# A change to a kernel

A Trainium2 kernel in Tile. Each change is traced through the code before it is run; then its result is given, and at the end why.

## The inputs

The reference program's inputs, by name, type and shape:

~~~text
L0_attn_x: float32 [8, 512, 256]
L0_attn_qkv_w: float32 [768, 256]
L0_attn_qkv_b: float32 [768]
L0_attn_w1w: float32 [64, 256]
L0_attn_w2w: float32 [64, 256]
L0_attn_r1w: float32 [64, 256]
L0_attn_r2w: float32 [64, 256]
L0_attn_memv_w: float32 [256, 256]
L0_attn_memv_b: float32 [256]
L0_attn_memg_w: float32 [16, 256]
L0_attn_memg_b: float32 [16]
L0_attn_mem_scale: float32 [16]
L0_attn_iter_mix: float32 []
L0_attn_out_w: float32 [256, 256]
L0_attn_out_b: float32 [256]
L0_attn_decay_logits: float32 [16]
L0_ffn_w1: float32 [4, 256, 1024]
L0_ffn_b1: float32 [4, 1024]
L0_ffn_w2: float32 [4, 1024, 256]
L0_ffn_b2: float32 [4, 256]
L0_ffn_wr: float32 [256, 4]
L0_ffn_br: float32 [4]
~~~

## The kernel

This version passes the check below. Parts that the changes do not touch are left out, as marked.

~~~python
from contextlib import ExitStack
import concourse.bass as bass
import concourse.tile as tile
from concourse import mybir
from concourse._compat import with_exitstack
from concourse.bass_types import dram_disjoint_views
from concourse.masks import make_identity
F32 = mybir.dt.float32
F32R = mybir.dt.float32r
BF16 = mybir.dt.bfloat16
I32 = mybir.dt.int32
AF = mybir.ActivationFunctionType
ALU = mybir.AluOpType
AX = mybir.AxisListType
PSUM = bass.MemoryType.PSUM
DRAM = bass.MemoryType.DRAM
P = 128
B, T, D, H, DH = 8, 512, 256, 16, 16
NC = T // P
KD = D // P
E, HID = 4, 1024
KH = HID // P
NL = 6
# ... lines 24 to 28 left out
NST = 4
ROW = 3 * DH
MAXROW = P - 2
VW = 32
GT = 256
ZONE = B * T + GT
# ... lines 35 to 41 stand in the diff
R_G, R_S, R_R, R_A, R_N = 0, 16, 32, 36, 37
L_W1, L_R1, L_W2, L_R2, L_G, L_U, L_N = 0, 96, 192, 288, 384, 400, 496
def f32(ap):
    return ap.bitcast(F32)
@with_exitstack
def tile_plucker_attention_moe(
    ctx: ExitStack,
    tc: tile.TileContext,
    x: bass.AP,
    wqk: bass.AP,
    wv: bass.AP,
    wm: bass.AP,
    wl: bass.AP,
    wo: bass.AP,
    qkb: bass.AP,
# ... lines 57 to 68 left out
):
    nc = tc.nc
    ET = mybir.EngineType
    keep = ctx.enter_context(tc.tile_pool(name="keep", bufs=1))
# ... lines 73 to 76 left out
    dram = ctx.enter_context(tc.tile_pool(name="dram", bufs=1, space=DRAM))
    lists = nc.dram_tensor("lists", (IDLE + GT, RW), F32, kind="Internal").ap()
    ways = dram_disjoint_views(lists, 2 * B * NC + E + 1)
    acc = nc.dram_tensor("acc", (B * T + GT, D), F32, kind="Internal").ap()
    bgd = dram.tile([E, P, 2, KH], F32, name="bgd")
# ... lines 82 to 86 left out
    with ExitStack() as sa:
        cons = sa.enter_context(tc.tile_pool(name="cons", bufs=1))
        sp_ = ExitStack()
        early = sp_.enter_context(tc.tile_pool(name="early", bufs=1, side="right"))
        px = sa.enter_context(tc.tile_pool(name="px", bufs=4))
        q1 = sa.enter_context(tc.tile_pool(name="q1", bufs=1))
        q2 = sa.enter_context(tc.tile_pool(name="q2", bufs=2))
# ... lines 94 to 101 left out
        ps_s = sa.enter_context(tc.tile_pool(name="ps_s", bufs=2, space=PSUM))
        ps_t = sa.enter_context(tc.tile_pool(name="ps_t", bufs=2, space=PSUM))
        ps_o = sa.enter_context(tc.tile_pool(name="ps_o", bufs=1, space=PSUM))
        def mm(name):
            return ps_mm.tile([P, 512], F32, tag="mm", name=name)
        xs = {}
        su = ExitStack()
        p1 = p2 = su.enter_context(tc.tile_pool(name="su", bufs=2, side="right"))
        def load_x(b):
            xs[b] = px.tile([P, NC, RW], F32, tag="x", name=f"x{b}")
            nc.sync.dma_start(
                out=xs[b][:, :, :D], in_=x[b * T : (b + 1) * T, :].rearrange("(c p) d -> p c d", p=P)
            )
        def by_rows(src):
            return src.rearrange("(k p) m -> p k m", p=P)
        def split_weight(src, n, name, eng, st=None, pool=early):
# ... lines 118 to 139 left out
        wps = mm("wps")
# ... lines 141 to 149 left out
        wo_s = split_weight(None, D, "wo", nc.vector, wof, cons)
        wr_sb = cons.tile([P, KD, E], F32, name="wr_sb")
        nc.sync.dma_start(out=wr_sb, in_=wr.rearrange("(k p) m -> p k m", p=P))
        b1g = keep.tile([P, E, 2, KH], F32, name="b1g")
        nc.sync.dma_start(out=b1g[:, :, 0, :], in_=b1.rearrange("p (e k) -> p e k", e=E))
# ... lines 155 to 160 stand in the diff
        causal = cons.tile([P, T], BF16, name="causal")
        nc.gpsimd.memset(causal, 0.0)
        nc.gpsimd.affine_select(
            out=causal[:, T - P :],
            in_=causal[:, T - P :],
            compare_op=ALU.is_ge,
            fill=-BIG,
            base=0,
            pattern=[[-1, P]],
            channel_multiplier=1,
# ... lines 171 to 179 stand in the diff
            base=0,
# ... lines 181 to 188 stand in the diff
        nc.gpsimd.memset(lower, 0.0)
        for e in range(1, E):
            nc.gpsimd.memset(lower[:, e, 0:e], 1.0)
        at_ = (tops, tops, mid, mid)
# ... lines 193 to 197 left out
        vps = [at_[2 * i].tile([P, NC, H, VW], F32, name=f"vp{i}") for i in range(2)]
# ... lines 199 to 201 left out
        mbr = early.tile([2, D], F32R, name="mbr")
        mbs = p1.tile([1, 2, D], F32R, name="mbs")
# ... lines 204 to 236 left out
        base = cons.tile([H, 2], F32, name="base")
# ... lines 238 to 244 left out
        for i in range(2):
# ... lines 246 to 259 left out
            for c in range(NC):
                at = (i * NC + c) * H
# ... lines 262 to 265 left out
        def three(ps, lhs, rhs, more=False):
# ... lines 267 to 276 left out
        p1, p2 = q1, q2
        e1 = sp_.enter_context(tc.tile_pool(name="e1", bufs=1, side="right"))
        e2 = sp_.enter_context(tc.tile_pool(name="e2", bufs=2, side="right"))
        pm = sp_.enter_context(tc.tile_pool(name="pm", bufs=4, side="right"))
        mems, scrs, xsps, vals = {}, {}, {}, {}
        def stack(b, g):
            at = (4 * b + g) % NST
# ... lines 284 to 300 left out
        def chain(fs, n=1):
            def one(i):
                fs[i]()
                if i + 1 < len(fs):
                    later(lambda: one(i + 1), n)
            later(lambda: one(0), n)
        def project(b):
            xb = xs[b][:, :, :D]
            xsp = xsps[b] = e1.tile([P, 2, KD, T], F32R, tag="xsp", name=f"xsp{b}")
            for cc in range(NC // 2):
# ... lines 311 to 317 left out
                def post(cc=cc, tp=tp):
                    cols = slice(cc * 2 * P, (cc + 1) * 2 * P)
                    tpv = tp.rearrange("p (k t) -> p k t", k=KD)
                    nc.scalar.copy(xsp[:, 0, :, cols], tpv)
                    def rest():
                        nc.vector.tensor_tensor(
                            xsp[:, 1, :, cols], tpv, f32(xsp[:, 0, :, cols]), ALU.subtract
                        )
                    return rest
                yield post
            for half in range(2):
                for m in (half, 2 + half):
# ... lines 330 to 335 left out
                    def post(m=m, ps=ps):
                        sp = e2.tile([P, 2, T], F32R, tag="qksp", name=f"qksp{b}_{m}")
                        bias = qkb_sb[:, m : m + 1]
                        nc.scalar.activation(sp[:, 0, :], ps, AF.Identity, bias=bias)
                        nc.scalar.activation(f32(sp[:, 1, :]), ps, AF.Identity, bias=bias)
                        scr = scrs[b, m] = dr.tile(
                            [8, ROW, T], F32, tag=f"scr{m}", name=f"scr{b}_{m}"
                        )
                        def rest():
                            nc.gpsimd.tensor_tensor(
                                sp[:, 1, :], f32(sp[:, 1, :]), f32(sp[:, 0, :]), ALU.subtract
                            )
                            for i, a in enumerate((0, 0, 1) if m < 2 else (0, 1, 0)):
                                nc.sync.dma_start(
                                    out=scr[:, i * DH : (i + 1) * DH, :], in_=f32(sp[:, a, :])
                                )
                        return rest
                    yield post
        def lines(b):
            xsp = xsps[b]
            pl = e1.tile([P, NC, L_N], F32, tag="pl", name=f"pl{b}")
            for c in range(NC):
# ... lines 358 to 363 left out
                def post(c=c, ps=ps):
                    nc.scalar.copy(pl[:, c, L_R1:], ps[:, : L_N - L_R1])
                    if c < NC - 1:
                        return
                    nc.gpsimd.memset(pl[0:1, 0, L_W1:L_R1], 0.0)
                    nc.sync.dma_start(
                        out=pl[1:P, :, L_W1:L_R1], in_=pl[0 : P - 1, :, L_U:]
                    )
                    nc.sync.dma_start(
                        out=pl[0:1, 1:NC, L_W1:L_R1], in_=pl[P - 1 : P, 0 : NC - 1, L_U:]
                    )
                    arg = vals[b, "arg"] = e2.tile([P, 2, NC, H], F32, tag="arg", name=f"arg{b}")
                    later(
                        lambda: nc.vector.tensor_tensor(
                            arg[:, 1], pl[:, :, L_G:L_U],
                            rowb[:, R_G : R_G + H].unsqueeze(1).to_broadcast([P, NC, H]), ALU.add,
                        ),
                        2,
                    )
                vals[b, "pl"] = pl
                yield post
        def remember(b):
            pl = vals.pop((b, "pl"))
            a1 = pl[:, :, L_W1:L_W2].rearrange("p c (g n) -> p c g n", n=6)
            a2 = pl[:, :, L_W2:L_G].rearrange("p c (g n) -> p c g n", n=6)
            G = 2 * H
            t1 = e1.tile([P, NC, G, NL], F32, tag="t1", name=f"t1_{b}")
            t2 = e1.tile([P, NC, G, NL], F32, tag="t2", name=f"t2_{b}")
# ... lines 392 to 405 left out
            pool.tensor_tensor(
                t2[:, :, :, 3:6], a1[:, :, :, 3:6], a2[:, :, :, 2:5], ALU.mult
            )
            yield
            lw = e1.tile([P, NC, H, NL], F32, tag="lw", name=f"lw{b}")
            lr = e1.tile([P, NC, H, NL], F32, tag="lr", name=f"lr{b}")
            pool.tensor_tensor(lw, t1[:, :, :H, :], t2[:, :, :H, :], ALU.subtract)
            yield
            for lo, hi in ((0, 3), (3, 0)):
                pool.tensor_tensor(
                    lr[:, :, :, lo : lo + 3],
                    t1[:, :, H:, hi : hi + 3],
                    t2[:, :, H:, hi : hi + 3],
                    ALU.subtract,
# ... lines 420 to 431 stand in the diff
                    lambda: nc.vector.tensor_reduce(rn[:, 1, :], sqs[1], AX.X, ALU.add),
                    lambda: nc.vector.tensor_scalar(rn, rn, 1e-24, None, ALU.max),
                    lambda: nc.vector.reciprocal(rn, rn),
                ]
            )
            yield
            full = [P, NC, H, NL]
            sw = e1.tile([P, NC, H], F32, tag="sw", name=f"sw{b}")
# ... lines 440 to 500 stand in the diff
            each = [P, NC, H]
            sg = e1.tile(each, F32, tag="sg", name=f"sg{b}")
            gated = e2.tile([P, NC], F32, tag="gated", name=f"gated{b}")
            nc.vector.tensor_scalar(mix, lr, al[:, 1:2], None, ALU.mult)
            chain(
                [
                    lambda: nc.vector.scalar_tensor_tensor(
                        mix.rearrange(flat), rdm.rearrange(flat), al[:, 0:1], mix.rearrange(flat),
                        ALU.mult, ALU.add,
                    ),
                    lambda: pool.tensor_tensor(mix, mix, rdm, ALU.mult),
# ... lines 512 to 544 left out
        def values(b):
            xsp = xsps.pop(b)
            vp = vps[b % 2]
            for c in range(NC):
# ... lines 549 to 556 left out
                def post(c=c, ps=ps):
                    nc.scalar.copy(
                        vp[:, c, :, 0:DH], ps[:, :D].rearrange("p (h d) -> p h d", d=DH)
                    )
                    mems[b, c] = pm.tile([P, D], F32, tag="mem", name=f"mem{b}_{c}")
                    nc.scalar.copy(mems[b, c], ps[:, D:])
                    at = xs[b][:, c, :D]
                    nc.gpsimd.tensor_tensor(at, at, cvec, ALU.add)
                yield post
        lows = {}
        def scores(b, h):
            at, p, r = (4 * b + h // 4) % NST, h % 4 // 2, h % 2
# ... lines 569 to 590 left out
        def greatest(b, g):
            at = (4 * b + g) % NST
# ... lines 593 to 601 left out
            def post():
                lt = p2.tile([32, P], F32R, tag="lt", name=f"lt{b}_{g}")
                nc.scalar.copy(lt, tp[:32, :P])
                nc.sync.dma_start(
                    out=f32(qst[at][MAXROW:]).rearrange("s i j t -> s (i j t)"), in_=f32(lt)
                )
# ... lines 608 to 612 left out
        def weigh(b, g):
            at = (4 * b + g) % NST
            pts = {}
            def bank(i, heads):
# ... lines 617 to 635 left out
                if (i, heads) in ((0, (3,)), (1, (3,)), (2, (1, 3))):
                    for _, at0 in SHARE[i]:
                        diag = pts[i][:, :, at0 : at0 + P]
                        nc.gpsimd.affine_select(
                            out=diag, in_=diag, compare_op=ALU.is_ge, fill=0.0,
                            base=0, pattern=[[0, 4], [1, P]], channel_multiplier=-1,
# ... lines 642 to 644 left out
                    outs[b, g, "ps"] = ps_o.tile([P, T], F32, tag="o", name=f"o{b}_{g}")
# ... lines 646 to 664 left out
            def turn(c):
                tp = mm(f"otp{b}_{c}")
                for g in range(4):
                    nc.tensor.transpose(
                        tp[:, g * P : (g + 1) * P], outs[b, g][:, c * P : (c + 1) * P], ident
                    )
                def after():
                    tv = tp.rearrange("p (h w) -> p h w", w=VW)
                    rr = p2.tile([P, H, 1], F32, tag="rr", name=f"rr{b}_{c}")
                    nc.vector.reciprocal(rr, tv[:, :, DH : DH + 1])
                    so[c] = p2.tile([P, D], F32, tag="so", name=f"so{b}_{c}")
                    nc.vector.tensor_tensor(
                        so[c].rearrange("p (h d) -> p h d", h=H), tv[:, :, :DH],
                        rr.to_broadcast([P, H, DH]), ALU.mult,
                    )
                return after
# ... lines 681 to 714 left out
                        sq = p1.tile([P, D], BF16, tag="sq", name=f"sqy{b}_{i}")
# ... lines 716 to 747 left out
        def route(b):
            row = xs[b]
# ... lines 750 to 789 left out
            def choose():
# ... lines 791 to 796 left out
                nc.gpsimd.iota(
                    row[:, :, R_ID : R_ID + 1].bitcast(I32), pattern=[[P, NC], [0, 1]],
                    base=b * T, channel_multiplier=1,
# ... lines 800 to 824 left out
            def gates2():
                nc.vector.reciprocal(top, top)
                got = row[:, :, R_GATE : R_GATE + E]
# ... lines 828 to 843 left out
            at = p2.tile([P, 2, NC], I32, tag="at", name=f"at{b}")
            def places():
                place = p2.tile(few, F32, tag="place", name=f"place{b}")
# ... lines 847 to 852 left out
                for k in range(2):
# ... lines 854 to 857 left out
                    nc.vector.tensor_reduce(atf[:, k, :], mine, AX.X, ALU.add)
                nc.vector.tensor_copy(at, atf)
            yield places
            for c in range(NC):
                for k in range(2):
                    nc.gpsimd.indirect_dma_start(
                        out=ways[(b * NC + c) * 2 + k],
                        out_offset=bass.IndirectOffsetOnAxis(ap=at[:, k, c : c + 1], axis=0),
                        in_=row[:, c, :],
                        in_offset=None,
                    )
                    yield
        w2r, csum = [], []
        def expert_weights(pool, raws):
# ... lines 872 to 922 stand in the diff
            lo, hi = ((0, LEAD), (LEAD, G))[i]
            n = hi - lo
# ... lines 925 to 931 stand in the diff
            until = small([P, E + 1], "until")
            past = small([P, n, E], "past")
            ge = small([P, n], "ge")
            skip = small([P, E], "skip")
            row0 = small([P, n], "row0")
            reg = small([P, 2, n], "reg", I32)
            pick = small([P, n, E], "pick")
            tables[i] = (lo, reg, pick)
# ... lines 940 to 951 stand in the diff
                )
                v.tensor_reduce(groups, full, AX.X, ALU.add)
            def cut():
                if i == 1:
                    v.tensor_tensor(groups, groups, used[:, :E], ALU.subtract)
# ... lines 957 to 993 left out
        TG = GT // P
        view = "(c p) d -> p c d"
        def idle_rows():
            idle = late["idle"]
# ... lines 998 to 1000 left out
            for e in range(E):
# ... lines 1002 to 1005 left out
                nc.sync.dma_start(
                    out=ways[2 * B * NC + e][bass.ds(end, GT), :].rearrange(view, p=P), in_=idle
                )
        late = {}
        group = {}
        ended = []
        accs = dram_disjoint_views(acc, TG)
        fins = dram_disjoint_views(out, TG)
        def reg_of(g, i, engine, most):
            lo, reg, _ = tables[int(g >= LEAD)]
            return nc.values_load(
                reg[0:1, i, g - lo : g - lo + 1], engines=[engine], min_val=0, max_val=most
            )
        def fetch_rows(g):
            xg = late["xg"][g % 6]
# ... lines 1021 to 1043 stand in the diff
            xg = group[g]["xg"]
            prev = late["f2"].tile([P, TG, D], F32, tag="prev", name=f"prev{g}")
            for c in range(TG):
                nc.gpsimd.indirect_dma_start(
                    out=prev[:, c, :], out_offset=None,
                    in_=acc[: LEAD_B * T, :] if g < LEAD else acc[:, :], in_offset=ids(g, c),
                )
            lo, _, pick = tables[int(g >= LEAD)]
            mine = late["f2"].tile([P, TG, E], F32, tag="fmine", name=f"fmine{g}")
            nc.vector.tensor_tensor(
                mine, xg[:, :, R_GATE : R_GATE + E],
                pick[:, g - lo : g - lo + 1, :].to_broadcast([P, TG, E]), ALU.mult,
            )
            gate = late["f2"].tile([P, TG], F32, tag="gate", name=f"gate{g}")
            nc.vector.tensor_reduce(gate, mine, AX.X, ALU.add)
            group[g].update(prev=prev, gate=gate)
        def turn(g):
            xg = group[g]["xg"]
            tp = mm(f"xt{g}").rearrange("p (k t) -> p k t", k=KD)
            for k in range(KD):
                for i in range(TG):
                    nc.tensor.transpose(
                        tp[:, k, i * P : (i + 1) * P], xg[:, i, k * P : (k + 1) * P], ident
                    )
            xsp = late["f2"].tile([P, 2, KD, GT], F32R, tag="xgs", name=f"xgs{g}")
            nc.scalar.copy(xsp[:, 0], tp)
            nc.vector.tensor_tensor(xsp[:, 1], tp, f32(xsp[:, 0]), ALU.subtract)
# ... lines 1071 to 1083 stand in the diff
            gr["hf"][m] = hf = late["f3"].tile([P, GT], F32, tag="hf", name=f"hf{g}_{m}")
            nc.scalar.activation(hf, ps, AF.Gelu, bias=gr["bg"][:, 0, m : m + 1])
        def lead(g, m):
            gr = group[g]
            bg, hf = gr["bg"], gr["hf"].pop(m)
            gr["hs"][m] = hs = late["f6"].tile([P, 2, GT], F32R, tag="hs", name=f"hs{g}_{m}")
            nc.scalar.activation(hs[:, 0, :], hf, AF.Identity, bias=bg[:, 1, m : m + 1])
            nc.vector.scalar_tensor_tensor(
                hs[:, 1, :], hf, bg[:, 1, m : m + 1], f32(hs[:, 0, :]), ALU.add, ALU.subtract
            )
        def outputs(g, m):
# ... lines 1095 to 1104 stand in the diff
                    nc.tensor.matmul(
                        gr["ps"][:, c * D : (c + 1) * D], lhsT=hs[:, a, c * P : (c + 1) * P],
                        rhs=w2r[0][:, bass.ds(gr["e"], 1), w, m, :].rearrange("p e d -> p (e d)"),
                        start=(c == 0 and m == 0 and n == 0),
                        stop=(c == TG - 1 and m == KH - 1 and n == 2),
                    )
        def add(g):
            gr = group[g]
            gr["z"] = z = late["f2"].tile([P, TG, D], F32, tag="z", name=f"z{g}")
            for c in range(TG):
                nc.vector.scalar_tensor_tensor(
                    z[:, c, :], gr["ps"][:, c * D : (c + 1) * D], gr["gate"][:, c : c + 1],
                    gr["prev"][:, c, :], ALU.mult, ALU.add,
                )
                nc.gpsimd.indirect_dma_start(
                    out=accs[c], out_offset=ids(g, c), in_=z[:, c, :], in_offset=None
                )
        def finish(g):
            gr = group[g]
# ... lines 1124 to 1146 left out
            for c in range(TG):
# ... lines 1148 to 1150 left out
                for p in first:
                    tc.add_manual_dep(
                        store.ins, p.ins.name,
                        mybir.DependencyInfo(
                            mybir.DependencyClass.Sync, mybir.DependencyReason.DATA
                        ),
                        reason="a row's results in their order",
                    )
# ... lines 1159 to 1170 stand in the diff
                if before_ is not None:
                    lead(*before_)
                before_ = (g, m) if g < G else None
# ... lines 1174 to 1227 stand in the diff
        }
        def step(kind, b):
            if not 0 <= b < B:
                return
            if (kind, b) not in work:
                work[kind, b] = made[kind](b)
            f = next(work[kind, b], None)
            if f is not None:
                later(f)
        def aux(names, b, h):
            settle()
            for k in names:
# ... lines 1240 to 1243 left out
                elif k in "OR":
                    step(k, b - (2 if k == "R" and h < 8 else 1))
                elif k == "r":
                    step("R", b - 2)
                elif k == "W":
                    if "W" in work:
                        f = next(work["W"], None)
                        if f is not None:
                            later(f)
                elif k in "gG":
                    q = 4 * b + h // 4 - 1
                    if 0 <= q < 4 * B:
                        if k == "g":
                            work["G", q] = greatest(q // 4, q % 4)
                        f = next(work["G", q])
# ... lines 1259 to 1306 stand in the diff
                    if i == 0:
                        turns[w] = weigh(w // 4, w % 4)
                    for bank in BANKS[(0, 3, 6, 8)[i] : (3, 6, 8, 10)[i]]:
                        banks.append((turns[w][0], bank))
                    if i == 3:
                        sums.append((turns[w][1], 0))
# ... lines 1313 to 1318 stand in the diff
                        banks[j][0](*banks[j][1])
                    next(tri, None)
# ... lines 1321 to 1327 stand in the diff
            for s in range(SWITCH, END):
                slot(s)
            settle()
            heavy.close()
            late["f1"] = sa.enter_context(tc.tile_pool(name="f1", bufs=1, reuse_waits="tile"))
            for k, n in (("f2", 2), ("f3", 3), ("f6", 6)):
                late[k] = sa.enter_context(tc.tile_pool(name=k, bufs=n, reuse_waits="tile"))
# ... lines 1335 to 1341 stand in the diff
                base=B * T, channel_multiplier=1,
            )
            nc.sync.dma_start(out=acc[B * T :, :].rearrange(view, p=P), in_=late["idle"][:, :, :D])
# ... lines 1345 to 1354 stand in the diff
                assert not pending
                yield from idle_rows()
                for f in table(1):
                    f()
                    yield
                late["done"] = True
# ... lines 1361 to 1368 stand in the diff
    comps = [0, 1, 2, 3, 1, 2]
    def lines(w):
        return w.reshape(H, 4, D)[:, comps, :].reshape(H * 6, D)
    qkv_w, qkv_b = a["attn_qkv_w"], a["attn_qkv_b"]
    arrays = {
        "x": a["attn_x"].reshape(B * T, D),
# ... lines 1375 to 1402 left out
def kernel(**inputs):
# ... lines 1404 to 1407 left out
    for name, v in arrays_of(inputs).items():
        feeds[f"in_{name}"] = v
        dt = mybir.dt.from_np(v.dtype)
        args.append(nc.dram_tensor(f"in_{name}", v.shape, dt, kind="ExternalInput").ap())
    args.append(nc.dram_tensor("out_y", (B * T + GT, D), F32, kind="ExternalOutput").ap())
# ... lines 1413 to 1416 left out
~~~

## The check

Each version is built for the chip and then run in the instruction-level simulator with its race detector on. The run must end, and the outputs must be finite and agree with the reference within bounds. A version can fail by a data race, a semaphore race, a deadlock, NaN or inf, wrong values, a read of memory that it has not written, or a refusal by the build. The simulator fills memory that was never written with NaN and refuses most reads of bytes that still belong to an earlier tile. Tile gives a tile its slot at its first write; tiles of one tag take their slots in the order in which the code first writes them, while other ready work may be reordered; a deadlock over slots is found when the kernel is built.

## Change 1, to the kernel above

~~~diff
--- before.py
+++ after.py
@@ -35,7 +35,7 @@
 G = 2 * B * T // GT + E - 1
 IDLE = E * ZONE
 NG = B * T // GT
-LEAD, LEAD_B = 10, 6
+LEAD, LEAD_B = 14, 5
 assert LEAD <= (2 * LEAD_B * T - E * (GT - 1)) // GT
 RW = 264
 R_GATE, R_ID = D, D + E
@@ -155,6 +155,15 @@
         gel = keep.tile([P, E, KH], F32, name="gel")
         nc.scalar.activation(gel, b1g[:, :, 0, :], AF.Gelu)
         nc.vector.tensor_scalar(b1g[:, :, 1, :], gel, -1.0, None, ALU.mult)
+        gelr = keep.tile([P, 2, E, KH], F32R, name="gelr")
+        nc.vector.tensor_copy(gelr[:, 0], gel)
+        nc.vector.tensor_tensor(gelr[:, 1], gel, f32(gelr[:, 0]), ALU.subtract)
+        numi = cons.tile([P, G], I32, name="numi")
+        nc.gpsimd.iota(numi, pattern=[[1, G]], base=0, channel_multiplier=0)
+        nums = cons.tile([P, G], F32, name="nums")
+        nc.gpsimd.tensor_copy(nums, numi)
+        steps = cons.tile([P, NG], F32, name="steps")
+        nc.gpsimd.tensor_scalar(steps, nums[:, :NG], float(GT), None, ALU.mult)
         nc.sync.dma_start(out=bgd.rearrange("e p s k -> p e s k"), in_=b1g)
         vb_sb = cons.tile([P, KD], F32, name="vb_sb")
         nc.sync.dma_start(out=vb_sb, in_=vb)
@@ -171,9 +180,9 @@
         )
         ones = cons.tile([P, P], F32, name="ones")
         nc.gpsimd.memset(ones, 1.0)
-        before = cons.tile([P, P], F32, name="before")
+        tri = p1.tile([P, P], F32, tag="tri", name="tri")
         nc.gpsimd.affine_select(
-            out=before,
+            out=tri,
             in_=ones,
             compare_op=ALU.is_gt,
             fill=0.0,
@@ -181,8 +190,12 @@
             pattern=[[1, P]],
             channel_multiplier=-1,
         )
+        before = early.tile([P, P], F32R, name="before")
+        nc.gpsimd.tensor_copy(before, tri)
+        onesr = early.tile([P, P], F32R, name="onesr")
+        nc.gpsimd.tensor_copy(onesr, ones)
         before_b = cons.tile([P, P], BF16, name="before_b")
-        nc.gpsimd.tensor_copy(before_b, before)
+        nc.gpsimd.tensor_copy(before_b, tri)
         ones_b = cons.tile([P, P], BF16, name="ones_b")
         nc.gpsimd.memset(ones_b, 1.0)
         lower = cons.tile([P, E, E], F32, name="lower")
@@ -420,12 +433,13 @@
                 )
             yield
             rn = e1.tile([P, 2, NC * H], F32, tag="rn", name=f"rn{b}")
-            NO = H * NL * NL
+            both = [P, 2, NC, H, NL]
+            rdm_mix = e1.tile(both, F32, tag="t2", name=f"rdm_mix{b}")
+            rdm, mix = rdm_mix[:, 0], rdm_mix[:, 1]
             sqs = []
             for i, ln in enumerate((lw, lr)):
-                sq = e2.tile([P, NO], F32, tag="ou", name=f"sq{b}_{i}")[:, : NC * H * NL]
-                sqs.append(sq.rearrange("p (c n) -> p c n", n=NL))
-                nc.scalar.square(sq.rearrange("p (c h n) -> p c h n", c=NC, h=H), ln)
+                nc.scalar.square(rdm_mix[:, i], ln)
+                sqs.append(rdm_mix[:, i].rearrange("p c h n -> p (c h) n"))
             chain(
                 [
                     lambda: nc.vector.tensor_reduce(rn[:, 0, :], sqs[0], AX.X, ALU.add),
@@ -440,61 +454,73 @@
             pool.tensor_tensor(
                 sw, rn[:, 0, :].rearrange("p (c h) -> p c h", h=H), dec[:, 1], ALU.mult
             )
-            both = [P, 2, NC, H, NL]
             lws_lrd = e1.tile(both, F32, tag="t1", name=f"lws_lrd{b}")
             lws, lrd = lws_lrd[:, 0], lws_lrd[:, 1]
-            rdm_mix = e1.tile(both, F32, tag="t2", name=f"rdm_mix{b}")
-            rdm, mix = rdm_mix[:, 0], rdm_mix[:, 1]
             pool.tensor_tensor(lws, lw, sw.unsqueeze(3).to_broadcast(full), ALU.mult)
+            HF, NO = H // 2, H // 2 * NL * NL
+            mat = [P, HF, NL, NL]
             ous = {}
-            def outer(c):
-                ous[c] = ou = e2.tile([P, NO], F32, tag="ou", name=f"ou{b}_{c}")
-                mat = [P, H, NL, NL]
+            cuts = e1.tile([P, 3, 2, NO], F32R, tag="pl", name=f"cuts{b}")
+            cuts = [cuts[:, i] for i in range(3)]
+            cuts.append(e1.tile([P, 2, NO], F32R, tag="cut", name=f"cut{b}"))
+            got, n_cut = {}, [0]
+            def split(key, x, eng):
+                got[key] = at = cuts[n_cut[0] % 4]
+                n_cut[0] += 1
+                chain(
+                    [
+                        lambda: nc.scalar.copy(at[:, 0, :], x),
+                        lambda: eng.tensor_tensor(at[:, 1, :], x, f32(at[:, 0, :]), ALU.subtract),
+                    ]
+                )
+            def ahead(i):
+                if i >= 2 * NC:
+                    return
+                hf, c = divmod(i, NC)
+                if c > 1:
+                    if c == 2:
+                        ous["run"] = e1.tile([P, NO], F32, tag="run", name=f"run{b}_{hf}")
+                    run = ous["run"]
+                    pool.tensor_tensor(run, run if c > 2 else ous[i - 2, 0], ous[i - 1, 0], ALU.add)
+                    split((i, 1), run, nc.vector)
+                hs = slice(hf * HF, (hf + 1) * HF)
+                ous[i, 0] = ou = e2.tile([P, NO], F32, tag="ou", name=f"ou{b}_{i}")
                 pool.tensor_tensor(
-                    ou.rearrange("p (h i j) -> p h i j", h=H, i=NL),
-                    lws[:, c].unsqueeze(3).to_broadcast(mat),
-                    lw[:, c].unsqueeze(2).to_broadcast(mat),
+                    ou.rearrange("p (h i j) -> p h i j", h=HF, i=NL),
+                    lws[:, c, hs].unsqueeze(3).to_broadcast(mat),
+                    lw[:, c, hs].unsqueeze(2).to_broadcast(mat),
                     ALU.mult,
                 )
-            yield
-            outer(0)
+                split((i, 0), ou, pool)
+            yield
+            ahead(0)
             pool.tensor_tensor(lrd, lr, dec[:, 0].unsqueeze(3).to_broadcast(full), ALU.mult)
             yield
-            run = None
-            for c in range(NC):
-                ou = ous.pop(c)
-                for hf in range(2):
-                    cols = slice(hf * (NO // 2), (hf + 1) * (NO // 2))
-                    ps = mm(f"cum{b}_{c}_{hf}")
-                    nc.tensor.matmul(
-                        ps[:, : NO // 2], lhsT=before, rhs=ou[:, cols],
-                        start=True, stop=(run is None),
-                    )
-                    if run is not None:
+            ahead(1)
+            yield
+            for i in range(2 * NC):
+                hf, c = divmod(i, NC)
+                ps = mm(f"cum{b}_{hf}")[:, :NO]
+                parts = [(before, got[i, 0])]
+                if c > 0:
+                    parts.append((onesr, got[(i, 1) if c > 1 else (i - 1, 0)]))
+                n = 2 * len(parts)
+                for lhsT, x in parts:
+                    for k in range(2):
+                        n -= 1
                         nc.tensor.matmul(
-                            ps[:, : NO // 2], lhsT=ones, rhs=run[:, cols], start=False, stop=True
+                            ps, lhsT=lhsT, rhs=x[:, k],
+                            start=(lhsT is before and k == 0), stop=(n == 0),
                         )
-                    if (c, hf) in ((0, 0), (1, 1), (2, 0)):
-                        outer(c + 1)
-                    if (c, hf) == (0, 1):
-                        run = ou
-                    if (c, hf) == (1, 0):
-                        new = e1.tile([P, NO], F32, tag="run", name=f"run{b}")
-                        pool.tensor_tensor(new, run, ou, ALU.add)
-                    if (c, hf) == (1, 1):
-                        run = new
-                    if (c, hf) == (2, 1):
-                        pool.tensor_tensor(run, run, ou, ALU.add)
-                    def post(c=c, hf=hf, ps=ps):
-                        pv = ps[:, : NO // 2].rearrange("p (h i j) -> p h i j", h=H // 2, i=NL)
-                        hs = slice(hf * (H // 2), (hf + 1) * (H // 2))
-                        nc.vector.tensor_tensor(
-                            pv, pv,
-                            lrd[:, c, hs, :].unsqueeze(2).to_broadcast([P, H // 2, NL, NL]),
-                            ALU.mult,
-                        )
-                        nc.vector.tensor_reduce(rdm[:, c, hs, :], pv, AX.X, ALU.add)
-                    yield post
+                def post(i=i, c=c, hf=hf, ps=ps):
+                    ahead(i + 2)
+                    hs = slice(hf * HF, (hf + 1) * HF)
+                    pv = ps.rearrange("p (h i j) -> p h i j", h=HF, i=NL)
+                    nc.vector.tensor_tensor(
+                        pv, pv, lrd[:, c, hs, :].unsqueeze(2).to_broadcast(mat), ALU.mult
+                    )
+                    nc.vector.tensor_reduce(rdm[:, c, hs, :], pv, AX.X, ALU.add)
+                yield post
             flat = "p c h n -> p (c h n)"
             arg = vals.pop((b, "arg"))
             score = arg[:, 0].rearrange("p c h -> p (c h)")
@@ -872,51 +898,53 @@
             w2r.append(pool.tile([P, E, 2, KH, D], F32R, name="w2r"))
             csum.append(pool.tile([P, D], F32, name="csum"))
             w, cs = w2r[0], csum[0]
-            bb = keep.tile([E, D], F32, name="b2b") if 0 else raws.tile([E, D], F32, tag="b2b", bufs=1, name="b2b")
-            parts = raws.tile([P, 2, D], F32, tag="cparts", bufs=1, name="cparts")
-            n = 1
-            pieces = [(e, q) for e in range(E) for q in range(KH // n)]
+            late["spare"] = px.tile([P, NC, RW], F32, tag="x", name="spare")
+            bb = raws.tile([E, D], F32, name="b2b")
+            pieces = [(e, q) for e in range(E) for q in range(KH)]
             got = {}
             def load(i):
                 e, q = pieces[i]
-                got[i] = raws.tile([P, n, D], F32, tag="raw", name=f"w2raw{e}_{q}")
+                got[i] = late["spare"][:, i % 4, :D]
                 nc.sync.dma_start(
                     out=got[i],
-                    in_=w2[e].rearrange("(m p) d -> p m d", p=P)[:, q * n : (q + 1) * n, :],
-                )
-            load(0)
-            load(1)
+                    in_=w2[e].rearrange("(m p) d -> p m d", p=P)[:, q, :],
+                )
+            for i in range(4):
+                load(i)
             nc.sync.dma_start(out=bb, in_=b2)
             yield
             for i, (e, q) in enumerate(pieces):
                 raw = got.pop(i)
-                ms = slice(q * n, (q + 1) * n)
-                nc.scalar.copy(w[:, e, 0, ms, :], raw)
-                for k in range(n):
-                    by, part = gel[:, e, q * n + k : q * n + k + 1], parts[:, i % 2, :]
-                    if i < 2:
-                        nc.vector.tensor_scalar(part, raw[:, k, :], by, None, ALU.mult)
-                    else:
-                        nc.vector.scalar_tensor_tensor(
-                            part, raw[:, k, :], by, part, ALU.mult, ALU.add
-                        )
+                nc.scalar.copy(w[:, e, 0, q, :], raw)
                 nc.vector.tensor_tensor(
-                    w[:, e, 1, ms, :], raw, f32(w[:, e, 0, ms, :]), ALU.subtract
-                )
-                if i + 2 < len(pieces):
-                    load(i + 2)
+                    w[:, e, 1, q, :], raw, f32(w[:, e, 0, q, :]), ALU.subtract
+                )
+                if i + 4 < len(pieces):
+                    load(i + 4)
                 if i % 2:
                     yield
             ps = mm("csum")
-            for i in range(2):
-                nc.tensor.matmul(
-                    ps[:, :D], lhsT=ones, rhs=parts[:, i, :], start=(i == 0), stop=False
-                )
+            n = 3 * len(pieces)
+            for i, (e, q) in enumerate(pieces):
+                for a, k in ((0, 0), (0, 1), (1, 0)):
+                    n -= 1
+                    nc.tensor.matmul(
+                        ps[:1, :D], lhsT=gelr[:, a, e, q : q + 1], rhs=w[:, e, k, q, :],
+                        start=(i + a + k == 0), stop=(n == 0),
+                    )
+                if i % 4 == 3 and n:
+                    yield
+            row = raws.tile([1, D], F32, name="csrow")
+            def post():
+                nc.vector.tensor_copy(row, ps[:1, :D])
+            yield post
+            yield
+            ps = mm("csums")
+            nc.tensor.matmul(ps[:, :D], lhsT=ones[:1, :], rhs=row, start=True, stop=False)
             nc.tensor.matmul(ps[:, :D], lhsT=ones[:E, :], rhs=bb, start=False, stop=True)
-            def post():
+            def post2(ps=ps):
                 nc.vector.tensor_copy(cs, ps[:, :D])
-            yield post
-        steps = cons.tile([P, NG], F32, name="steps")
+            yield post2
         used = cons.tile([P, E + 1], F32, name="used")
         tables = {}
         def table(i):
@@ -925,7 +953,7 @@
             pool = late["f1"] if i else cons
             def small(shape, name, dt=F32):
                 return pool.tile(shape, dt, name=f"{name}{i}")
-            num = small([P, n], "num")
+            num = nums[:, :n]
             count = small([P, E], "count")
             full = small([P, E, NG], "full")
             groups = small([P, E], "groups")
@@ -940,12 +968,10 @@
             wide, long = [P, E, NG], [P, n, E]
             v = nc.vector
             def whole():
-                nc.gpsimd.iota(reg[:, 0, :], pattern=[[1, n]], base=0, channel_multiplier=0)
                 v.tensor_tensor(count, ends, starts, ALU.subtract)
                 if i == 0:
                     v.tensor_scalar(count, count, float(1 - GT), None, ALU.add)
             def fill():
-                v.tensor_copy(num, reg[:, 0, :])
                 v.tensor_tensor(
                     full, count.unsqueeze(2).to_broadcast(wide),
                     steps.unsqueeze(1).to_broadcast(wide), ALU.is_gt,
@@ -1021,23 +1047,30 @@
             at = reg_of(g, 0, ET.SP, IDLE)
             nc.sync.dma_start(out=xg, in_=lists[bass.ds(at, GT), :].rearrange(view, p=P))
             group[g] = dict(xg=xg, hs={}, hf={})
-        def fetch_weights(g):
+        PARTS = [(k, half) for half in range(2) for k in range(KD)]
+        def fetch_weights(g, i):
             gr = group[g]
-            gr["w1g"], gr["raw"], gr["bg"] = late["w1g"][g % 2], late["raw"], late["bg"][g % 4]
-            e = reg_of(g, 1, ET.SP, E - 1)
+            if i == 0:
+                gr["bg"] = late["bg"][g % 4]
+                gr["e"] = reg_of(g, 1, ET.SP, E - 1)
+                nc.sync.dma_start(
+                    out=gr["bg"], in_=bgd[bass.ds(gr["e"], 1)].rearrange("e p s k -> p (e s) k")
+                )
+            k, half = PARTS[i]
             nc.sync.dma_start(
-                out=gr["raw"], in_=w1[bass.ds(e, 1)].rearrange("e (k p) h -> p (e k) h", p=P)
-            )
-            nc.sync.dma_start(
-                out=gr["bg"], in_=bgd[bass.ds(e, 1)].rearrange("e p s k -> p (e s) k")
+                out=late["raw"][i],
+                in_=w1[bass.ds(gr["e"], 1)].rearrange("e (k p) h -> p (e k) h", p=P)[
+                    :, k, half * (HID // 2) : (half + 1) * (HID // 2)
+                ],
             )
         def ids(g, c):
             return bass.IndirectOffsetOnAxis(
                 ap=group[g]["xg"][:, c, R_ID : R_ID + 1].bitcast(I32), axis=0
             )
-        def split(g, k, half):
+        def split(g, i):
+            k, half = PARTS[i]
             cols = slice(half * (HID // 2), (half + 1) * (HID // 2))
-            w1g, raw = group[g]["w1g"], group[g]["raw"][:, k, cols]
+            w1g, raw = late["w1g"][g % 2], late["raw"][i]
             nc.scalar.copy(w1g[:, 0, k, cols], raw)
             nc.vector.tensor_tensor(w1g[:, 1, k, cols], raw, f32(w1g[:, 0, k, cols]), ALU.subtract)
         def gather(g):
@@ -1071,13 +1104,12 @@
             group[g]["xsp"] = xsp
         def hidden(g, m):
             gr = group[g]
-            pool, tag = ((ps_s, "s"), (ps_t, "t"))[m % 2]
-            ps = pool.tile([P, T], F32, tag=tag, name=f"h{g}_{m}")[:, :GT]
+            ps = late["h"][(g * KH + m) % 3][:, :GT]
             n = 0
             for k in range(KD):
                 for w, a in ((0, 0), (0, 1), (1, 0)):
                     nc.tensor.matmul(
-                        ps, lhsT=gr["w1g"][:, w, k, m * P : (m + 1) * P],
+                        ps, lhsT=late["w1g"][g % 2][:, w, k, m * P : (m + 1) * P],
                         rhs=gr["xsp"][:, a, k, :], start=(n == 0), stop=(n == 3 * KD - 1),
                     )
                     n += 1
@@ -1095,10 +1127,7 @@
             gr = group[g]
             if m == 0:
                 gr["e"] = reg_of(g, 1, ET.PE, E - 1)
-                if g % 2:
-                    gr["ps"] = mm(f"y{g}")
-                else:
-                    gr["ps"] = ps_o.tile([P, T], F32, tag="o", name=f"y{g}")
+                gr["ps"] = late["y"][g % 2]
             hs = gr["hs"].pop(m)
             for c in range(TG):
                 for n, (a, w) in enumerate(((0, 0), (0, 1), (1, 0))):
@@ -1159,12 +1188,12 @@
                 ended.append(store)
             group.pop(g)
             yield
+        SPLITS = (3, 4, 7, 1)
         LAGY = 4
-        HALVES = [(k, half) for half in range(2) for k in range(KD)]
         def experts():
-            fin = iter(())
+            fins_ = []
             before_ = None
-            for s in range(G * KH + LAGY + 8):
+            for s in range(G * KH + 20):
                 g, m = divmod(s, KH)
                 if g < G:
                     hidden(g, m)
@@ -1174,54 +1203,101 @@
                 n = s - LAGY
                 if 0 <= n < G * KH:
                     outputs(*divmod(n, KH))
-                if g + 1 < G:
-                    if m == 1:
-                        fetch_weights(g + 1)
-                    if m == 2 and g + 2 < G:
-                        fetch_rows(g + 2)
-                    if m >= 5:
-                        split(g + 1, *HALVES[m - 5])
-                    if m == 5:
-                        turn(g + 1)
-                if m == 0 and 0 < g < G:
-                    split(g, *HALVES[3])
-                g -= 1
-                if 0 <= g:
-                    if m == LAGY:
-                        add(g)
-                        fin = finish(g)
-                    if m == LAGY + 1:
-                        next(fin)
-                        if g + 1 < G:
-                            gather(g + 1)
-                    if m > LAGY + 1:
-                        next(fin)
+                if m == 0 and g + 2 < G:
+                    fetch_rows(g + 2)
+                if m in SPLITS:
+                    i = SPLITS.index(m)
+                    to = g + 1 if m > 2 else g
+                    if 0 < to < G:
+                        split(to, i)
+                        if to + 1 < G:
+                            fetch_weights(to + 1, i)
+                if m == 5 and g + 1 < G:
+                    turn(g + 1)
+                if m == LAGY and 0 <= g - 1 < G:
+                    add(g - 1)
+                    fins_.append(finish(g - 1))
+                if m == LAGY + 1 and 0 <= g - 1 < G:
+                    next(fins_[0])
+                    if g < G:
+                        gather(g)
+                if m in (0, 2) and fins_:
+                    next(fins_[0])
+                    if m == 2:
+                        fins_.pop(0)
                 yield
         LAG = 6
         SWITCH = 16 * (B - 1) + 14
         END = 16 * B + LAG + 2
+        FIRST = """
+            X m m
+            X m m
+            X m m
+            X m m
+            g,m X G,L
+            m L L
+            L X -
+            - M M
+            g,M M,m m,G
+            M M M
+            V V -
+            M M M
+            g,V M M,G
+            V M M
+            - M M
+            M - M
+        """
         PLAN = """
-            gX m G,R
-            X m m
-            L,R m r
-            m L,r X
-            g,m L,r X,G
-            L X,r -
-            X m,r M
-            m,r M V,W
-            g,O,M O G,V,W,M
-            O O,M O,r,W
-            O,M V,W O
-            O,M O O,W
-            g,M O,r G,O,W
-            M V,W M
-            M R M,W
-            M,W - R,W
+            gX X G,R
+            m,X L L
+            m,R L L
+            X r -
+            gX,m M,m M,G
+            X,r M M
+            M r M
+            r M V
+            g,O O V,G
+            O O,M O,M,r
+            O M O,V
+            O,M O O,M
+            g,O,r M O,G
+            M V M
+            - R,M -
+            M - R,M
         """
-        PLAN = [
-            [[k for k in place if k not in ",-"] for place in line.split()]
-            for line in PLAN.strip().splitlines()
-        ]
+        LAST = """
+            g - G,R
+            m - -
+            m,R - r
+            - r -
+            g m m,G
+            W r W
+            W r W
+            W r W
+            g,O,W O G,O,W
+            O,W r W
+            O,W O,W O
+            O,W O O,W
+            g,O,W O,W G,O,W
+            W W r
+            W R W
+            W - R
+            g,W W,R G,W
+            W W W
+            W R W
+            W r W
+            r W r
+            W r W
+            r - r
+            - r -
+        """
+        FIRST, PLAN, LAST = (
+            [
+                [[k for k in place if k not in ",-"] for place in line.split()]
+                for line in plan.strip().splitlines()
+            ]
+            for plan in (FIRST, PLAN, LAST)
+        )
         work = {}
         made = {
             "X": project, "L": lines, "V": values, "M": remember, "O": post, "R": route
@@ -1259,48 +1335,49 @@
                         if f is not None:
                             later(f)
         with tc.manual_schedule(engines={ET.PE, ET.Activation, ET.DVE, ET.Pool}):
-            for k in "X X - L X L X L L S X X V V M M V M M V M M M - - - - M M M M M M".split():
+            for k in "X X - L X L X L L S X X V V M M V M M V M M M - - - - M M M".split():
                 if k == "S":
                     stack(0, 0)
                     stack(0, 1)
                 aux(k.strip("-S"), -1, 0)
-            stepi = cons.tile([P, NG], I32, name="stepi")
-            nc.gpsimd.iota(stepi, pattern=[[GT, NG]], base=0, channel_multiplier=0)
-            nc.vector.tensor_copy(steps, stepi)
             turns = {}
             def slot(s):
                 b, h = divmod(s, 16)
                 q = s + LAG
-                if h == 0 and b + 1 < B:
-                    load_x(b + 1)
+                if s == 0:
+                    load_x(1)
+                if h == 13 and b + 2 < B:
+                    load_x(b + 2)
                 if q % 4 == 0 and 8 <= q < 16 * B:
                     stack(q // 16, q % 16 // 4)
-                if s == 16 * (B - 1) + 7:
+                if s == 16 * (B - 1) + 5:
                     sp_.close()
                     last = sa.enter_context(
                         tc.tile_pool(name="last", bufs=1, side="right", reuse_waits="tile")
                     )
                     raws = sa.enter_context(
-                        tc.tile_pool(name="raws", bufs=2, side="right", reuse_waits="tile")
+                        tc.tile_pool(name="raws", bufs=1, side="right", reuse_waits="tile")
                     )
                     work["W"] = expert_weights(last, raws)
-                if s == 16 * (B - 1) + 8:
-                    chain(table(0))
+                if s == 16 * (LEAD_B + 1) + 4:
+                    chain(table(0), 4)
                 if s == SWITCH:
                     top.close()
                     fw = sa.enter_context(
                         tc.tile_pool(name="fw", bufs=1, side="right", reuse_waits="tile")
                     )
                     late["w1g"] = [fw.tile([P, 2, KD, HID], F32R, name="w1g0")]
-                    late["raw"] = fw.tile([P, KD, HID], F32, name="raw")
+                    late["raw"] = [fw.tile([P, HID // 2], F32, name=f"raw{i}") for i in range(4)]
                     two = px.tile([P, NC, RW], F32, tag="x", name="xg01")
                     late["xg"] = [two[:, i * TG : (i + 1) * TG, :] for i in range(2)]
                     late["bg"] = [fw.tile([P, 2, KH], F32, name=f"bg{i}") for i in range(4)]
                     fetch_rows(0)
-                    fetch_weights(0)
+                    for i in range(4):
+                        fetch_weights(0, i)
                     fetch_rows(1)
-                if 0 <= s - SWITCH - 6 < 4:
-                    split(0, *HALVES[s - SWITCH - 6])
+                if 0 <= s - SWITCH - 3 < 4:
+                    split(0, s - SWITCH - 3)
+                    fetch_weights(1, s - SWITCH - 3)
                 banks, sums = [], []
                 w, i = divmod(s - LAG, 4)
                 if 0 <= w < 4 * B:
@@ -1313,6 +1390,7 @@
                 if i < 2 and 0 <= w - 1 < 4 * B:
                     sums.append((turns[w - 1][1], 1 + i))
                 tri = scores(b, h) if b < B else iter(())
+                plan = (PLAN if b else FIRST)[h] if b < B - 1 else LAST[s - 16 * (B - 1)]
                 for j in range(3):
                     settle()
                     if j < len(banks):
@@ -1321,7 +1399,7 @@
                     if j == 1:
                         for f, a in sums:
                             f(a)
-                    aux(PLAN[h][j] + ["W"] * (b == B), b, h)
+                    aux(plan[j], b, h)
             for s in range(SWITCH):
                 slot(s)
         with tc.manual_schedule():
@@ -1335,7 +1413,7 @@
             f1 = late["f1"]
             late["w1g"].append(f1.tile([P, 2, KD, HID], F32R, name="w1g1"))
             late["xg"] += [f1.tile([P, TG, RW], F32, name=f"xg{i}") for i in range(2, 6)]
-            late["idle"] = px.tile([P, NC, RW], F32, tag="x", name="idle")[:, :TG, :]
+            late["idle"] = late["spare"][:, :TG, :]
             nc.gpsimd.memset(late["idle"], 0.0)
             nc.gpsimd.iota(
                 late["idle"][:, :, R_ID : R_ID + 1].bitcast(I32), pattern=[[P, TG], [0, 1]],
@@ -1345,10 +1423,18 @@
             nc.sync.dma_start(
                 out=ways[-1][IDLE : IDLE + GT, :].rearrange(view, p=P), in_=late["idle"]
             )
+            late["h"] = [
+                pool.tile([P, T], F32, tag=tag, name=f"h{i}")
+                for i, (pool, tag) in enumerate(((ps_s, "s"), (ps_s, "s"), (ps_t, "t")))
+            ]
+            late["y"] = [
+                pool.tile([P, T], F32, tag=tag, name=f"y{i}")
+                for i, (pool, tag) in enumerate(((ps_t, "t"), (ps_o, "o")))
+            ]
             turn(0)
             gather(0)
             def rest():
-                for k in "rOrOOOOOOOOOOO..............RRR......R.RRRRRRRR":
+                for k in "rOrOOOOOOOOOOO..............R..R..R.......R..R..R..R..R..R..R..R..R.":
                     aux(k.replace(".", ""), B, 15)
                     yield
                 settle()
@@ -1361,8 +1447,7 @@
             left = rest()
             for s, _ in enumerate(experts()):
                 assert "done" in late or s < (LEAD - 2) * KH
-                for _ in range(2):
-                    next(left, None)
+                next(left, None)
 def arrays_of(inputs):
     import numpy as np
     a = {k.split("_", 1)[1]: np.asarray(v) for k, v in inputs.items()}
~~~

### Trace

1. Hunks in order.
   - LEAD, LEAD_B become 14, 5.
   - `gelr`, `nums` and `steps` are built early. `before` and `onesr` become F32R in `early`, `before` made from a temporary `tri`.
   - `remember`: the squares go into `rdm_mix` (tag "t2"). The outer products are half width, with four cut buffers (three under tag "pl", one under "cut") and F32R matmuls.
   - `expert_weights`: raw pieces rotate through `late["spare"]` (px, tag "x"), and the bias sum becomes matmuls with `gelr`.
   - `table`: `num` becomes a slice of `nums`.
   - `fetch_weights` and `split` work in four parts. `hidden` and the outputs use fixed PSUM tiles.
   - `experts` has a new order. The plans become FIRST, PLAN and LAST.
   - Slot timing, px loads, `sp_.close()` and `rest` move.

2. LEAD. The assert gives (2·5·512 − 4·255)//256 = 4100//256 = 16, and 14 ≤ 16. The lead gathers read `acc[: LEAD_B * T, :]`, which is 2560 rows, and the first five batches supply the lead groups. The assert closes it.

3. `before` and `onesr`. `tri` is written by `affine_select` from `ones`, then copied by GpSimd to `before` and `before_b`; all are in SBUF. The later `tri = scores(...)` is local to `slot`, so it does not touch the tile. `num = nums[:, :n]` needs n ≤ G, and n is LEAD or G − LEAD. The second table must count from 0 as well: the removed iota had `base=0`, so the slice holds the same values.

4. `split` in `remember` queues a copy, then a subtraction, through `chain`. Does the matmul of trip i read the low half before it is traced? `later` and `settle` are left out. The unchanged code queues reduce, reduce, max, reciprocal on `rn`, yields once, and the next step reads `rn` into `sw`. That works only if the chained items have run before that step. Taken so, `ahead(0)` and `ahead(1)` are split before trips 0 and 1. The post of trip 0 calls `ahead(2)` in the first settle after trip 0. The evidence is indirect, so a residue stays.

5. Ring of four cuts. The order is (0,0)→0, (1,0)→1, (2,1)→2, (2,0)→3, (3,1)→0, (3,0)→1, (4,0)→2, (5,0)→3, (6,1)→0, (6,0)→1, (7,1)→2, (7,0)→3.
   - `ahead(3)`, in the post of trip 1, overwrites cuts 0 and 1. Trip 1 was the last reader of (0,0) and (1,0), since trip 2 reads only (2,0) and (2,1).
   - `ahead(7)`, in the post of trip 5, overwrites (4,0) and (5,0). Trip 5 read both.
   - Trip 6 reads cuts 0 and 1.

   No cut is lost.

6. `ou` has two buffers. At c == 2 the sum reads `ous[i-2, 0]` and `ous[i-1, 0]` before the new `ou` takes the slot of i−2. At c == 3 it reads `run` and `ous[i-1, 0]`. `run` is a fresh tile per half and its users are ordered through Tile. `cuts` is 3·2·288 = 1728 floats against 1984 for `pl`, so the tag does not grow. A PSUM group is 288 fp32 in one bank. `start` is set only for `before` with k = 0, and `stop` falls on the last of 2 or 4 matmuls. The Trainium skill's PSUM page has the first matmul of a group clear the written-bits and the rest accumulate, which is this form.

7. `rdm_mix` under "t2" is now written before `rn` is reduced. Its earlier owner t2 is last read by the `lr` subtraction, traced above. `post` overwrites `rdm` after the reductions have been traced. The buffer was allocated anyway.

8. Bias sum. The matmul reads `gelr[:, a, e, q:q+1]`, a [128,1] stationary operand, with `w[:, e, k, q, :]`, into `ps[:1, :D]`. `start=(i + a + k == 0)` holds for the first of 96 only. The omitted product (1,1) is low times low, as in every other three-product sum here. Then `ones[:1, :]` spreads the row to 128 partitions and `ones[:E, :]` adds `bb`. The old form summed the same products. The bank stays held over several yields while other "mm" tiles pass. Slots come from a free pool, so the remaining banks can serve them; their number is left out.

9. `spare`. Its four sub-slots are reloaded by `load(i + 4)` after the copy and subtraction of piece i are traced. In tag "x" the order is x0 to x7, spare, xg01. With four slots, spare takes the place of x4 and xg01 that of x5. Spare is first written from slot 117 on, and xg01 in slot 126. `load_x(b + 2)` at h = 13 takes the slot of batch b−2. That waits for batch b−2's last scatter, and the r steps stand in the rows before. The number of yields in `route` is partly left out, so the exact balance cannot be formed. This is the main scheduling risk, shared by the lists that the experts read.

10. W steps: 1 + 16 + 7 + 1 + 1 + 1 = 27. LAST offers more than 30 from row 5 on, so `csum` and `w2r` are complete before `experts`. LAST has 24 rows. Index s − 112 runs to 135 − 112 = 23, in range.

11. `sp_.close()` moves to row 5 of the last batch. The last m steps of LAST stand in row 4. `before`, `onesr` and the "cut" tiles are read only by `remember`, traced by then.

12. Weight parts. `SPLITS = (3, 4, 7, 1)`: for g = 0, parts 0, 1 and 2 of group 1 come at m = 3, 4, 7, and part 3 at g = 1, m = 1. Part 3 is half 1, whose columns `hidden` reads from m = 4. Parts 0 and 1 are half 0, needed at m = 0. Each `split(to, i)` precedes `fetch_weights(to + 1, i)` on the same raw buffer. `fetch_rows(g + 2)` at m = 0 creates `group[g + 2]` before m = 3 asks for it. `w1g[g % 2]` is rewritten from m = 3 of the next group, after `hidden(g, 7)`.

13. Output bank. `outputs(g−1, 7)` runs at step 8g + 3 and `add(g−1)` at 8g + 4. The outputs of g go to the other y bank. `gather(g)` at m = 5 follows the scatter of `add(g−1)`. `finish(g)` gets three nexts, at m = 5, 0, 2, as before. For g = G−1 the last is at 8G + 18, below 8G + 20. The two-buffer tiles of g are released before `gather(g + 2)` at m = 5. The h tiles rotate by three, each read by Gelu in its own step.

14. `rest` takes one next per step. Its string has 68 entries, then the idle rows and table(1). The assert allows s < 96, and `fetch_rows(14)` comes at step 96. The tail steps fit. `late["idle"]` reuses `spare` after all raw pieces have been read.

15. Weighing. No certain fault was found. The riskiest new access is `x[:, k]` of a cut in the cumulative matmul. It is closed by `ahead(i + 2)` in the post, granted that the chained items run in time, as for `rn`. Next are the scatter steps of `route` against the px slots, which cannot be counted fully. A miss there would surface as unwritten list rows. The forecast is a pass with that reserve.

Verdict before the run: it passes the check (chance of passing: 66 in 100).

### Result

The version produced NaN or inf.

~~~text
NonfiniteError: lists has 13992 nan elements, 20.703125%
~~~

## Trying a fix

Step 9 named this place but left the balance unformed. 13992 elements are 20.703125% of 67584 = 256 × 264, so one 256-row fetch from `lists` holds 53 rows never written. The old PLAN gives `route` of one batch 12 steps: two `R` in rows 14 and 15, then ten in the next batch's rows 0 to 12. The old `rest` also gives batch 7 twelve `R`. Eight of them are the scatters, so likely four come before. The new PLAN gives 2 + 8 = 10, which leaves both scatters of c = 3 untraced for batches 0 to 4, about a quarter of the rows. With LAST, batch 5 gets only 2 + 9 = 11. A repair supplies the missing steps before `load_x(b + 2)` at h = 13, or before `xg01` at SWITCH, and leaves the earlier steps where they stand.

~~~diff
--- before.py
+++ after.py
@@ -1259,6 +1259,6 @@
             g,O O V,G
             O O,M O,M,r
-            O M O,V
-            O,M O O,M
+            O M,r O,V
+            O,M O,r O,M
             g,O,r M O,G
             M V M
@@ -1277,5 +1277,5 @@
             g,O,W O G,O,W
             O,W r W
-            O,W O,W O
+            O,W O,W O,r
             O,W O O,W
             g,O,W O,W G,O,W
~~~

Batches 0 to 4 now get 12 `route` steps by row 12, and batch 5 gets 12 by row 13 of LAST. Batch 6 has 11 plus two in `rest`, batch 7 has 12. Every scatter is then traced before its px slot passes on, and a surplus step only returns None. No tile is added. The remaining risks are the left-out yields of `route`, the moment at which `table(0)` reads `ends`, and a later fault in the expert part that the NaN hid. Chance of passing: 77 in 100.

The patched version passed the check.

The run confirms that the three added `r` steps are enough; the patched version was not run on a chip. The patch cures the fault and gives up nothing of the change. That `route` needs 12 steps rests on left-out lines, as the "likely" in the try's cause says. The LAST hunk was not tested alone, so batch 5's need for its twelfth step is counted, not proven. The plans show no other generator short of steps.

## Why change 1 failed

The rule is the code's: `step` runs one `next` of `route(b)`, and a generator does only what is stepped. The places of the rows are computed in `places`, ahead of the scatters, so rows whose scatter is never stepped still hold places in `lists`. Before the change the old PLAN and `rest` stepped each batch exactly 12 times, which protected these lines. A chip would be harmed too: stale rows, gates and ids, and tokens lost.

The trace in hindsight. Step 9 went wrong. It said of `route` that "the exact balance cannot be formed" because its yields are partly left out. The balance needed only a count of `r` and `R` per batch, set against the deleted PLAN and against `rest`, where batch 7 has its only source of steps.

Step 9 also took it that the `r` steps "stand in the rows before" `load_x` without counting them. Step 10 counted `W` against its yields, but no step did so for `route`. Step 15 named the right symptom, unwritten list rows, yet still weighed it as a reserve.

Step 13 gave a wrong number. `finish(G - 1)` is appended at step 8G + 4 and gets its nexts at 8G + 5, 8G + 8 and 8G + 10, so the last is not at 8G + 18. It still lies below 8G + 20, and nothing failed by it. Its "as before" holds for the number of nexts only: the old code took them at m = 5, 6 and 7.

To carry over. When a change rewrites a hand-made plan that steps generators, count the steps each batch receives over all plans and the tail, up to the point where its results or buffers are needed. Compare that with the generator's yields or, where they are not at hand and have not changed, with the old plan's count. A generator that falls short drops its last pieces silently.
